# Moving the stores of the transposed probability blocks from the Pool queue to the SP and Activation queues

A Trainium2 kernel in raw Bass, reviewed for correctness before it was run.

## The reference

~~~python
import numpy as np
import jax
import jax.numpy as jnp
def _softmax(x, axis=-1):
    return jax.nn.softmax(x, axis=axis)
def _gelu(x):
    return jax.nn.gelu(x, approximate=True)
def _silu(x):
    return jax.nn.silu(x)
def _sigmoid(x):
    return jax.nn.sigmoid(x)
def _layernorm(x, axis=-1, eps=1e-05):
    m = jnp.mean(x, axis=axis, keepdims=True)
    v = jnp.var(x, axis=axis, keepdims=True)
    return (x - m) / jnp.sqrt(v + eps)
def _scatter_add(tgt, idx, src, axis=0):
    return tgt.at[idx].add(src)
def _segment_sum(src, seg, n):
    return jax.ops.segment_sum(src, seg, n)
kernel_name = 'mk_perceiver_d1_seqx_r4_6521ad'
def setup_inputs(seed: int=0):
    np.random.seed(seed)
    _w = jnp.asarray
    def _rec_inputs():
        import jax
        import jax.numpy as jnp
        _rk = jax.random.key(seed)
        x = -0.0005146 + 1 * jax.random.normal(jax.random.fold_in(_rk, 1), (2, 64, 256), jnp.float32)
        _lenS = 64 - jax.random.randint(jax.random.fold_in(_rk, 7), (2,), 0, max(1, 64 // 4) + 1, jnp.int32)
        _lenS2 = 1024 - jax.random.randint(jax.random.fold_in(_rk, 8), (2,), 0, max(1, 1024 // 4) + 1, jnp.int32)
        _ctx_1024P = jax.random.normal(jax.random.fold_in(_rk, 11), (2, 16, 256), jnp.float32)
        _ctx_1024c = jax.random.dirichlet(jax.random.fold_in(_rk, 511), 0.3 * jnp.ones((16,), jnp.float32), (2, 1024))
        _ctx_1024t = jnp.einsum('bsk,bkd->bsd', _ctx_1024c, _ctx_1024P)
        _ctx_1024t = _ctx_1024t * jax.lax.rsqrt(jnp.mean(jnp.square(_ctx_1024t)) + 1e-12) * 0.953939
        ctx_1024 = -0.000392918 + 0.999932 * (_ctx_1024t + 0.3 * jax.random.normal(jax.random.fold_in(_rk, 611), (2, 1024, 256), jnp.float32))
        _validS = jnp.arange(64)[None, :] < _lenS[:, None]
        _validS2 = jnp.arange(1024)[None, :] < _lenS2[:, None]
        _causal = jnp.tril(jnp.ones((64, 64), dtype=bool))
        mask_BxS2_bf1 = jnp.ones((2, 1024), dtype=bool)
        return (x, ctx_1024, mask_BxS2_bf1)
    x, ctx_1024, mask_BxS2_bf1 = _rec_inputs()
    def _L0_xattn_setup():
        import jax, jax.numpy as jnp
        import numpy as np
        DIM = 256
        DIM_LATENT = 256
        DIM_HEAD = 64
        HEADS = 16
        INNER = HEADS * DIM_HEAD
        def layernorm(x, g, b, eps=1e-05):
            m = jnp.mean(x, axis=-1, keepdims=True)
            v = jnp.mean((x - m) ** 2, axis=-1, keepdims=True)
            return (x - m) / jnp.sqrt(v + eps) * g + b
        def rmsnorm(x, gamma, eps=1e-08):
            n = jnp.linalg.norm(x, axis=-1, keepdims=True) * x.shape[-1] ** (-0.5)
            return x / jnp.maximum(n, eps) * gamma
        key = jax.random.key(seed)
        ks = jax.random.split(key, 8)
        b, n, m = (4, 1024, 128)
        x = jax.random.normal(ks[0], (b, n, DIM), dtype=jnp.float32)
        latents = jax.random.normal(ks[1], (b, m, DIM_LATENT), dtype=jnp.float32)
        mask = jnp.ones((b, n), dtype=bool)
        s = 0.02
        return {'x': x, 'latents': latents, 'mask': mask, 'ln_x_g': jnp.ones((DIM,), jnp.float32), 'ln_x_b': jnp.zeros((DIM,), jnp.float32), 'ln_l_g': jnp.ones((DIM_LATENT,), jnp.float32), 'ln_l_b': jnp.zeros((DIM_LATENT,), jnp.float32), 'qn_g': jnp.ones((DIM_HEAD,), jnp.float32), 'kn_g': jnp.ones((DIM_HEAD,), jnp.float32), 'Wq': jax.random.normal(ks[2], (DIM_LATENT, INNER), jnp.float32) * s, 'Wkv': jax.random.normal(ks[3], (DIM, 2 * INNER), jnp.float32) * s, 'Wout': jax.random.normal(ks[4], (INNER, DIM_LATENT), jnp.float32) * s, 'bout': jnp.zeros((DIM_LATENT,), jnp.float32)}
    _L0_xattn_all = _L0_xattn_setup()
    _L0_xattn_in = {k: v for k, v in _L0_xattn_all.items() if k in ('ln_x_g', 'ln_x_b', 'ln_l_g', 'ln_l_b', 'qn_g', 'kn_g', 'Wq', 'Wkv', 'Wout', 'bout')}
    del _L0_xattn_all
    def _L0_attn_setup():
        import jax, jax.numpy as jnp
        import numpy as np
        SEQ, BATCH, HIDDEN = (512, 2, 256)
        NUM_HEADS, HEAD_DIM = (16, 64)
        LN_EPS = 1e-06
        NEG_INF = -10000000000.0
        key = jax.random.key(seed)
        k1, k2, k3 = jax.random.split(key, 3)
        inputs_q = jax.random.normal(k1, (SEQ, BATCH, HIDDEN), dtype=jnp.float32)
        ln_scale = jnp.ones((HIDDEN,), dtype=jnp.float32)
        ln_bias = jnp.zeros((HIDDEN,), dtype=jnp.float32)
        qkv_kernel = jax.random.normal(k2, (HIDDEN, 3, NUM_HEADS * HEAD_DIM), dtype=jnp.float32) / np.sqrt(HIDDEN).astype(np.float32)
        out_kernel = jax.random.normal(k3, (NUM_HEADS * HEAD_DIM, HIDDEN), dtype=jnp.float32) / np.sqrt(NUM_HEADS * HEAD_DIM).astype(np.float32)
        return {'inputs_q': inputs_q, 'ln_scale': ln_scale, 'ln_bias': ln_bias, 'qkv_kernel': qkv_kernel, 'out_kernel': out_kernel}
    _L0_attn_all = _L0_attn_setup()
    _L0_attn_in = {k: v for k, v in _L0_attn_all.items() if k in ('ln_scale', 'ln_bias', 'qkv_kernel', 'out_kernel')}
    del _L0_attn_all
    def _L0_ffn_setup():
        import jax, jax.numpy as jnp
        import numpy as np
        LN_EPS = 1e-05
        def entmax15(z):
            z = z / 2.0
            z = z - jnp.max(z, axis=-1, keepdims=True)
            zs = -jnp.sort(-z, axis=-1)
            k = jnp.arange(1, z.shape[-1] + 1, dtype=z.dtype)
            mean = jnp.cumsum(zs, axis=-1) / k
            meansq = jnp.cumsum(zs * zs, axis=-1) / k
            ss = k * (meansq - jnp.square(mean))
            delta = (1.0 - ss) / k
            tau = mean - jnp.sqrt(jnp.clip(delta, 0.0))
            support = jnp.sum((tau <= zs).astype(jnp.int32), axis=-1, keepdims=True)
            tau_star = jnp.take_along_axis(tau, support - 1, axis=-1)
            return jnp.square(jnp.clip(z - tau_star, 0.0))
        def layernorm_noaffine(v):
            m = jnp.mean(v, axis=-1, keepdims=True)
            var = jnp.mean(jnp.square(v - m), axis=-1, keepdims=True)
            return (v - m) / jnp.sqrt(var + LN_EPS)
        def cp_mumoe(x, gate, Win, Wout):
            ones = jnp.ones(x.shape[:-1] + (1,), x.dtype)
            xb = jnp.concatenate([x, ones], axis=-1)
            z = jnp.einsum('btd,dr->btr', xb, Win) * gate
            return jnp.einsum('btr,or->bto', z, Wout)
        key = jax.random.key(seed)
        ks = jax.random.split(key, 8)
        B, T, D, O, D2, E, R = (8, 512, 256, 1024, 256, 16, 128)
        s = lambda k, shape, scale: jax.random.normal(k, shape, jnp.float32) * scale
        return {'x': s(ks[0], (B, T, D), 1.0), 'proj': s(ks[1], (D, E), D ** (-0.5)), 'C1': s(ks[2], (E, R), E ** (-0.5)), 'Win1': s(ks[3], (D + 1, R), D ** (-0.5)), 'Wout1': s(ks[4], (O, R), R ** (-0.5)), 'C2': s(ks[5], (E, R), E ** (-0.5)), 'Win2': s(ks[6], (O + 1, R), O ** (-0.5)), 'Wout2': s(ks[7], (D2, R), R ** (-0.5))}
    _L0_ffn_all = _L0_ffn_setup()
    _L0_ffn_in = {k: v for k, v in _L0_ffn_all.items() if k in ('proj', 'C1', 'Win1', 'Wout1', 'C2', 'Win2', 'Wout2')}
    del _L0_ffn_all
    return {'x': x, 'ctx_1024': ctx_1024, 'mask_BxS2_bf1': mask_BxS2_bf1, 'L0_xattn_ln_x_g': _L0_xattn_in['ln_x_g'], 'L0_xattn_ln_x_b': _L0_xattn_in['ln_x_b'], 'L0_xattn_ln_l_g': _L0_xattn_in['ln_l_g'], 'L0_xattn_ln_l_b': _L0_xattn_in['ln_l_b'], 'L0_xattn_qn_g': _L0_xattn_in['qn_g'], 'L0_xattn_kn_g': _L0_xattn_in['kn_g'], 'L0_xattn_Wq': _L0_xattn_in['Wq'], 'L0_xattn_Wkv': _L0_xattn_in['Wkv'], 'L0_xattn_Wout': _L0_xattn_in['Wout'], 'L0_xattn_bout': _L0_xattn_in['bout'], 'L0_attn_ln_scale': _L0_attn_in['ln_scale'], 'L0_attn_ln_bias': _L0_attn_in['ln_bias'], 'L0_attn_qkv_kernel': _L0_attn_in['qkv_kernel'], 'L0_attn_out_kernel': _L0_attn_in['out_kernel'], 'L0_ffn_proj': _L0_ffn_in['proj'], 'L0_ffn_C1': _L0_ffn_in['C1'], 'L0_ffn_Win1': _L0_ffn_in['Win1'], 'L0_ffn_Wout1': _L0_ffn_in['Wout1'], 'L0_ffn_C2': _L0_ffn_in['C2'], 'L0_ffn_Win2': _L0_ffn_in['Win2'], 'L0_ffn_Wout2': _L0_ffn_in['Wout2']}
def reference(x, ctx_1024, mask_BxS2_bf1, L0_xattn_ln_x_g, L0_xattn_ln_x_b, L0_xattn_ln_l_g, L0_xattn_ln_l_b, L0_xattn_qn_g, L0_xattn_kn_g, L0_xattn_Wq, L0_xattn_Wkv, L0_xattn_Wout, L0_xattn_bout, L0_attn_ln_scale, L0_attn_ln_bias, L0_attn_qkv_kernel, L0_attn_out_kernel, L0_ffn_proj, L0_ffn_C1, L0_ffn_Win1, L0_ffn_Wout1, L0_ffn_C2, L0_ffn_Win2, L0_ffn_Wout2):
    import jax
    import jax.numpy as jnp
    def _L0_xattn_ref(x, latents, mask, ln_x_g, ln_x_b, ln_l_g, ln_l_b, qn_g, kn_g, Wq, Wkv, Wout, bout):
        import jax, jax.numpy as jnp
        import numpy as np
        DIM = 256
        DIM_LATENT = 256
        DIM_HEAD = 64
        HEADS = 16
        INNER = HEADS * DIM_HEAD
        def layernorm(x, g, b, eps=1e-05):
            m = jnp.mean(x, axis=-1, keepdims=True)
            v = jnp.mean((x - m) ** 2, axis=-1, keepdims=True)
            return (x - m) / jnp.sqrt(v + eps) * g + b
        def rmsnorm(x, gamma, eps=1e-08):
            n = jnp.linalg.norm(x, axis=-1, keepdims=True) * x.shape[-1] ** (-0.5)
            return x / jnp.maximum(n, eps) * gamma
        b, n, _ = x.shape
        m = latents.shape[1]
        h, d = (HEADS, DIM_HEAD)
        scale = d ** (-0.5)
        xn = layernorm(x, ln_x_g, ln_x_b)
        ln = layernorm(latents, ln_l_g, ln_l_b)
        q = (ln @ Wq).reshape(b, m, h, d).transpose(0, 2, 1, 3)
        kv = jnp.concatenate([xn @ Wkv, ln @ Wkv], axis=1)
        kv = kv.reshape(b, n + m, 2, h, d)
        k = kv[:, :, 0].transpose(0, 2, 1, 3)
        v = kv[:, :, 1].transpose(0, 2, 1, 3)
        qn = rmsnorm(q, qn_g) * scale
        kn = rmsnorm(k, kn_g)
        sim = jnp.einsum('bhid,bhjd->bhij', qn, kn)
        max_neg = -jnp.finfo(sim.dtype).max
        padded_mask = jnp.concatenate([mask, jnp.ones((b, m), bool)], axis=1)
        sim = jnp.where(padded_mask[:, None, None, :], sim, max_neg)
        attn = jax.nn.softmax(sim.astype(jnp.float32), axis=-1).astype(sim.dtype)
        out = jnp.einsum('bhij,bhjd->bhid', attn, v)
        out = out.transpose(0, 2, 1, 3).reshape(b, m, h * d)
        return out @ Wout + bout
    def _L0_attn_ref(inputs_q, ln_scale, ln_bias, qkv_kernel, out_kernel):
        import jax, jax.numpy as jnp
        import numpy as np
        SEQ, BATCH, HIDDEN = (512, 2, 256)
        NUM_HEADS, HEAD_DIM = (16, 64)
        LN_EPS = 1e-06
        NEG_INF = -10000000000.0
        s, b, h = inputs_q.shape
        mu = jnp.mean(inputs_q, axis=-1, keepdims=True)
        var = jnp.mean(jnp.square(inputs_q - mu), axis=-1, keepdims=True)
        ln_out = (inputs_q - mu) * jax.lax.rsqrt(var + LN_EPS) * ln_scale + ln_bias
        qkv = jnp.einsum('sbh,htk->stbk', ln_out, qkv_kernel)
        q = qkv[:, 0].reshape(s, b, NUM_HEADS, HEAD_DIM)
        k = qkv[:, 1].reshape(s, b, NUM_HEADS, HEAD_DIM)
        v = qkv[:, 2].reshape(s, b, NUM_HEADS, HEAD_DIM)
        scale = 1.0 / np.sqrt(HEAD_DIM).astype(np.float32)
        logits = jnp.einsum('qbhd,kbhd->bhqk', q, k) * scale
        causal = jnp.tril(jnp.ones((s, s), dtype=bool))
        logits = jnp.where(causal[None, None], logits, jnp.asarray(NEG_INF, logits.dtype))
        attn = jax.nn.softmax(logits, axis=-1)
        ctx = jnp.einsum('bhqk,kbhd->qbhd', attn, v).reshape(s, b, NUM_HEADS * HEAD_DIM)
        return jnp.einsum('sbk,kh->sbh', ctx, out_kernel)
    def _L0_ffn_ref(x, proj, C1, Win1, Wout1, C2, Win2, Wout2):
        import jax, jax.numpy as jnp
        import numpy as np
        LN_EPS = 1e-05
        def entmax15(z):
            z = z / 2.0
            z = z - jnp.max(z, axis=-1, keepdims=True)
            zs = -jnp.sort(-z, axis=-1)
            k = jnp.arange(1, z.shape[-1] + 1, dtype=z.dtype)
            mean = jnp.cumsum(zs, axis=-1) / k
            meansq = jnp.cumsum(zs * zs, axis=-1) / k
            ss = k * (meansq - jnp.square(mean))
            delta = (1.0 - ss) / k
            tau = mean - jnp.sqrt(jnp.clip(delta, 0.0))
            support = jnp.sum((tau <= zs).astype(jnp.int32), axis=-1, keepdims=True)
            tau_star = jnp.take_along_axis(tau, support - 1, axis=-1)
            return jnp.square(jnp.clip(z - tau_star, 0.0))
        def layernorm_noaffine(v):
            m = jnp.mean(v, axis=-1, keepdims=True)
            var = jnp.mean(jnp.square(v - m), axis=-1, keepdims=True)
            return (v - m) / jnp.sqrt(var + LN_EPS)
        def cp_mumoe(x, gate, Win, Wout):
            ones = jnp.ones(x.shape[:-1] + (1,), x.dtype)
            xb = jnp.concatenate([x, ones], axis=-1)
            z = jnp.einsum('btd,dr->btr', xb, Win) * gate
            return jnp.einsum('btr,or->bto', z, Wout)
        a = entmax15(layernorm_noaffine(jnp.einsum('btd,de->bte', x, proj)))
        g1 = jnp.einsum('bte,er->btr', a, C1)
        h = cp_mumoe(x, g1, Win1, Wout1)
        h = jax.nn.gelu(h, approximate=False)
        g2 = jnp.einsum('bte,er->btr', a, C2)
        return cp_mumoe(h, g2, Win2, Wout2)
    x = x + _L0_xattn_ref(ctx_1024, _layernorm(x, axis=-1), mask_BxS2_bf1, L0_xattn_ln_x_g, L0_xattn_ln_x_b, L0_xattn_ln_l_g, L0_xattn_ln_l_b, L0_xattn_qn_g, L0_xattn_kn_g, L0_xattn_Wq, L0_xattn_Wkv, L0_xattn_Wout, L0_xattn_bout)
    x = x + _L0_attn_ref(_layernorm(x, axis=-1), L0_attn_ln_scale, L0_attn_ln_bias, L0_attn_qkv_kernel, L0_attn_out_kernel)
    x = x + _L0_ffn_ref(_layernorm(x, axis=-1), L0_ffn_proj, L0_ffn_C1, L0_ffn_Win1, L0_ffn_Wout1, L0_ffn_C2, L0_ffn_Win2, L0_ffn_Wout2)
    return x
_drawn_inputs = setup_inputs
def setup_inputs(seed=0):
    import zlib
    import numpy as np
    out = dict(_drawn_inputs(seed))
    spreads = {'L0_xattn_ln_x_g': (1.0, 0.6),
     'L0_xattn_ln_x_b': (0.0, 0.379),
     'L0_xattn_ln_l_g': (1.0, 0.6),
     'L0_xattn_ln_l_b': (0.0, 0.8),
     'L0_xattn_qn_g': (1.0, 0.6),
     'L0_xattn_kn_g': (1.0, 0.6),
     'L0_xattn_bout': (0.0, 0.1),
     'L0_attn_ln_scale': (1.0, 0.2),
     'L0_attn_ln_bias': (0.0, 0.1)}
    factors = {'L0_ffn_proj': 5.316,
     'L0_ffn_C1': 5.294,
     'L0_ffn_Win1': 5.576,
     'L0_ffn_Wout1': 5.562,
     'L0_ffn_C2': 4.936,
     'L0_ffn_Win2': 4.996,
     'L0_ffn_Wout2': 5.228}
    for name, (base, spread) in spreads.items():
        noise = np.random.default_rng([zlib.crc32(name.encode()), seed]).standard_normal(out[name].shape)
        drawn = base * np.exp(spread * noise) if base else spread * noise
        out[name] = jnp.asarray(drawn.astype(out[name].dtype))
    for name, factor in factors.items():
        out[name] = (out[name] * factor).astype(out[name].dtype)
    return out
~~~

## The kernel before

This version failed with a semaphore race:

~~~text
SemaphoreRace: Pool (I-472) increments semaphore 161:pb_stored from 16 to 32 and is not ordered after SP (I-155)'s wait for it >= 16, which can be met by Pool (I-468) (incremented it to 16) and also by this update: on hardware the wait may pass after either.
~~~

Parts that the change does not touch are left out, as marked.

~~~python
import math
from contextlib import ExitStack
import concourse.bass as bass
from concourse import mybir
F32 = mybir.dt.float32
F32R = mybir.dt.float32r
BF16 = mybir.dt.bfloat16
ACT = mybir.ActivationFunctionType
ALU = mybir.AluOpType
AX = mybir.AxisListType
P = 128
BIG = 3.0e38
def perceiver_layer(nc, x, ctx, mask, ln_x_g, ln_x_b, ln_l_g, ln_l_b, qn_g, kn_g, Wq, Wkv, Wout, bout,
                    ln_scale, ln_bias, qkv_kernel, out_kernel, proj, C1, Win1, Wout1, C2, Win2, Wout2, out):
    B, M, D = x.shape
    J = ctx.shape[1]
    INNER = Wq.shape[1]
    DH = qn_g.shape[0]
    H = INNER // DH
    DC = D // P
    G = H // 2
    NT = J // P
    KW = J + M
    NB = NT + 1
    TILES = B * NT + 1
    UNITS = B * G
    FA = B * NT // 2
    QI = 2
    LT = 4
    ITEMS_A = FA + 2
    ITEMS = TILES + 1
    BLOCKED = range(ITEMS_A + 1, ITEMS - 2)
    QD = P // 4
    SPREAD = G + 2
    R = C1.shape[1]
    E = proj.shape[1]
    O = Wout1.shape[0]
    OC = O // P
# ... lines 39 to 47 left out
    with ExitStack() as stack:
        def sb(name, shape, dt=F32):
            return stack.enter_context(nc.sbuf_tensor(name, shape, dt))
        def sem(name):
            return stack.enter_context(nc.semaphore(name))
        def shared(first, then):
            with nc.sbuf_tensor(*first) as a:
# ... lines 55 to 156 left out
        p_spread = nc.dram_tensor("p_spread", [UNITS - SPREAD, P, J], F32, kind="Internal").ap()
        p_blocks = [xnh_room[:, 0:NT // 2, :].rearrange("p k d -> p (k d)"),
                    xnl_room[:, NT // 2:NT, :].rearrange("p k d -> p (k d)")]
        p_back = [xnh_room[:, NT // 2:NT, :].rearrange("p k d -> p (k d)"),
                  xnl_room[:, 0:NT // 2, :].rearrange("p k d -> p (k d)")]
        def pt_count(u, c):
            return 3 * u + c + 1 if u < SPREAD else 3 * SPREAD + u - SPREAD + 1
        def split_count(u, c):
            return 3 * u + c + 1 if u < SPREAD else 3 * SPREAD + 2 * (u - SPREAD) + (2 if c == 2 else 1)
        def spread_blocks(ap):
            return ap.rearrange("p (i c r) -> p c i r", i=4, r=QD)
        def probs_rows(ap):
            return ap[:, 0:NT, :].rearrange("p c (i r) -> p c i r", i=4)
        spread = nc.dram_tensor("spread", [len(BLOCKED), P, J], F32, kind="Internal").ap()
# ... lines 171 to 180 left out
        banks = stack.enter_context(nc.psum_tensor("banks", [P, 8, 512], F32))
# ... lines 182 to 235 left out
        kq_landed = sem("kq_landed")
        pb_ready = sem("pb_ready")
        mh_ps = sem("mh_ps")
        pb_stored = sem("pb_stored")
        pq_landed = [sem("pq_landed0"), sem("pq_landed1")]
        qg_ready = sem("qg_ready")
# ... lines 242 to 346 left out
        def split_unit(u):
            return u <= SPREAD + 1 and u % G > 0
        def splits(u):
            return u - u // G
        def v2_bank(h):
            return banks[:, 6 + h, :].rearrange("p (g s i) -> p g s i", g=4, s=2)
        def t3_bank(u, c):
# ... lines 354 to 357 left out
            if u >= G and c == 2:
                return 2 if u < SPREAD else (0, 6)[u % 2]
            return 0 if c != 1 or u < G else 6
        def u_bank(u):
# ... lines 362 to 372 left out
        def _(sp):
# ... lines 374 to 376 left out
            for k in range(B * NT):
                if k >= 4:
                    sp.wait_ge(xg_ready, k - 3)
                if k == 4:
                    sp.wait_ge(xt_ps, 2)
                sp.dma_start(raw[:, k % 4, :], ctx_tiles[k]).then_inc(w_ctx[k % 4], 16)
                if k == 0:
                    sp.dma_start(wraw[:, :, 512:1024], wkv_v[:, :, 512:1024]).then_inc(w_k[1], 16)
                if k == 1:
                    sp.wait_ge(w_k[1], 16)
                    sp.dma_start(rows[:, 0, :], row(ln_x_g)).then_inc(w_rows, 16)
                    sp.dma_start(rows[:, 1, :], row(ln_x_b)).then_inc(w_rows, 16)
                if k == 2:
                    sp.dma_start(wq_sb, wq_v).then_inc(w_q, 16)
                if k == 3:
                    for b in range(B):
                        sp.dma_start(mask8[:, b, :], mask[b:b + 1, :].to_broadcast([P, J])).then_inc(w_mask, 16)
                    with nc.allow_non_contiguous_dma(reason="four gain columns"):
                        for i, g in enumerate((qn_g, kn_g)):
                            for h in range(2):
                                sp.dma_start(qg[h * DH:(h + 1) * DH, i:i + 1],
                                             g.rearrange("(d a) -> d a", a=1)).then_inc(w_gain, 16)
                if k == 12:
                    sp.dma_start(rows[:, 2, :], row(bout)).then_inc(w_bout, 16)
                if k == 10:
                    sp.wait_ge(ln_ready, 1)
                    for b in range(B):
                        for half in range(2):
                            sp.dma_start(lat2[half * M:(half + 1) * M, b, :], lnf[b * M:(b + 1) * M, :]).then_inc(w_lat, 16)
            for i in BLOCKED:
                sp.wait_ge(kb_ready, blocked(i + 1))
                sp.dma_start(spread[blocked(i)], keys_home(i)).then_inc(kb_stored, 16)
                sp.wait_ge(kb_stored, 16 * blocked(i + 1))
                for c in range(4):
                    sp.dma_start(keys_home(i)[c * QD:(c + 1) * QD, :].rearrange("a (i m) -> a i m", i=4),
                                 spread[blocked(i)][:, c * D:(c + 1) * D].rearrange("(i a) m -> a i m", i=4)
                                 ).then_inc(kq_landed, 16)
            sp.wait_ge(k_ps, 2 * ITEMS)
            sp.dma_start(wout_sb[:, :, :], wout_v).then_inc(w_tail["wout"], 16)
            sp.wait_ge(s_ps, G)
            sp.dma_start(qkv_sb, qkv_v).then_inc(w_tail["qkv"], 16)
            sp.dma_start(cw[0:E, 0:R], C1).then_inc(w_tail["c"], 16)
            sp.dma_start(cw[0:E, R:2 * R], C2).then_inc(w_tail["c"], 16)
            sp.dma_start(proj_sb, proj.rearrange("(c p) e -> p c e", p=P)).then_inc(w_tail["c"], 16)
            sp.wait_ge(kt_ps, 2 * by_matmul(ITEMS))
            sp.wait_ge(kb_ready, blocked(ITEMS))
            sp.dma_start(win2_sb, Win2[0:O, :].rearrange("(c p) r -> p c r", p=P)).then_inc(w_tail["ffn_b"], 16)
            sp.wait_ge(xt_ps, TILES)
            sp.wait_ge(xnl_ready, B * NT)
            sp.dma_start(win1_sb, Win1[0:D, :].rearrange("(c p) r -> p c r", p=P)).then_inc(w_tail["ffn_b"], 16)
            sp.dma_start(outk_sb[:, :, 0:D], outk_v).then_inc(w_tail["outk"], 16)
            with nc.allow_non_contiguous_dma(reason="two bias columns"):
                sp.dma_start(bcols[:, 0:1], Win1[D:D + 1, :].rearrange("a r -> r a")).then_inc(w_tail["bias"], 16)
                sp.dma_start(bcols[:, 1:2], Win2[O:O + 1, :].rearrange("a r -> r a")).then_inc(w_tail["bias"], 16)
            sp.dma_start(rows[:, 0, :], row(ln_scale)).then_inc(w_tail["rows2"], 16)
            sp.dma_start(rows[:, 1, :], row(ln_bias)).then_inc(w_tail["rows2"], 16)
            for u in range(SPREAD, UNITS):
                n = u - SPREAD
                sp.wait_ge(pb_stored, 16 * (n + 1))
                if n >= 2:
                    sp.wait_ge(ptl_ready, split_count(u - 2, 0))
                for c in range(4):
                    sp.dma_start(p_back[n % 2][c * QD:(c + 1) * QD, :].rearrange("a (i m) -> a i m", i=4),
                                 p_spread[n][:, c * D:(c + 1) * D].rearrange("(i a) m -> a i m", i=4)
                                 ).then_inc(pq_landed[n % 2], 16)
            for q in range(4):
                sp.dma_start(wout1_sb[32 * q:32 * q + 32, :].rearrange("p (c r) -> p c r", r=32),
                             Wout1[:, 32 * q:32 * q + 32].rearrange("(c p) r -> p c r", p=32)).then_inc(w_tail["ffn_a"], 16)
            for q in range(4):
                sp.dma_start(wout2_sb[32 * q:32 * q + 32, :].rearrange("p (c r) -> p c r", r=32),
                             Wout2[:, 32 * q:32 * q + 32].rearrange("(c p) r -> p c r", p=32)).then_inc(w_tail["ffn_a"], 16)
            sp.wait_ge(out_ready, 1)
            sp.dma_start(out_rows, tail["fo"]).then_inc(stored, 16)
            sp.wait_ge(stored, 16)
        @block.gpsimd
        def _(pool):
            own = [0]
            def link(ins):
                own[0] += 1
                ins.then_inc(pchain, 1)
                pool.wait_ge(pchain, own[0])
            def rsqrt_var(mean_var, var_eps, dst, eps, scale=1.0):
                link(nc.gpsimd.tensor_scalar(var_eps, mean_var[:, 1:2], scale, eps, ALU.mult, ALU.add))
                return nc.gpsimd.tensor_tensor(dst, var_eps, mhalf[:, 0:1], ALU.pow)
            def tile_rstd(k):
                pool.wait_ge(mv_ready, k + 1)
                last = rsqrt_var(mv[:, k % 4, :], ve[:, k % 4:k % 4 + 1], rstd[:, k % 4:k % 4 + 1], 1e-5)
                if centered_by_act(k):
                    link(last)
                    last = nc.gpsimd.tensor_scalar(nmr[:, k % 4:k % 4 + 1], mv[:, k % 4, 0:1], -1.0, rstd[:, k % 4:k % 4 + 1],
                                                   ALU.mult, ALU.mult)
                last.then_inc(rstd_ready, 1)
            def norm_scale(k):
                wait_centered(pool, k)
                if k == 0:
                    pool.wait_ge(w_rows, 32)
                else:
                    pool.wait_ge(xn_ready, k)
                nc.gpsimd.tensor_tensor(xg[:, :], raw[:, k % 4, :], rows[:, 0, :], ALU.mult).then_inc(xg_ready, 1)
            def norm_shift(k):
                pool.wait_ge(xg_ready, k + 1)
                if k >= 2:
                    pool.wait_ge(xt_ps, k)
                    pool.wait_ge(xnl_ready, k - 1)
                nc.gpsimd.tensor_tensor(xn[:, k % 2, :], xg[:, :], rows[:, 1, :], ALU.add).then_inc(xn_ready, 1)
            def context_low(k):
                pool.wait_ge(xnh_ready, k + 1)
                nc.gpsimd.tensor_tensor(xnl[:, k, :], xn[:, k % 2, :], xnh[:, k, :].bitcast(F32),
                                        ALU.subtract).then_inc(xnl_ready, 1)
            def latents_twice(u):
                pool.wait_ge(exp_ready, u + 1)
                nc.gpsimd.tensor_copy(sp2[:, u % 2, KW:KW + M], sp2[:, u % 2, J:KW]).then_inc(twice_ready, 1)
            link(nc.gpsimd.memset(mhalf, -0.5))
            link(nc.gpsimd.memset(ident[:, :], 0.0))
            nc.gpsimd.affine_select(out=ident[:, :], in_=ident[:, :], compare_op=ALU.not_equal, fill=1.0, base=0,
                                    pattern=[[-1, P]], channel_multiplier=1).then_inc(consts, 1)
            nc.gpsimd.memset(lat_eps, 1e-10).then_inc(eps_ready, 1)
            nc.gpsimd.memset(mcol, -BIG)
            nc.gpsimd.memset(qbd[:, :, :], 0.0).then_inc(zeroed, 1)
            tile_rstd(0)
            nc.gpsimd.memset(mbias[:, :, J:KW], 0.0)
            tile_rstd(1)
            norm_scale(0)
            norm_shift(0)
            for i in range(ITEMS):
                if i > ITEMS_A:
                    pool.wait_ge(n2_ready, i + 1)
                    nc.gpsimd.tensor_tensor(rn[:, i % 2, :], n2[:, i % 2, :], mhalf, ALU.pow).then_inc(rnp_ready, 1)
                if i == ITEMS_A:
                    pool.wait_ge(lnh_ready, 1)
                    wait_centered(pool, i + 1)
                    pool.wait_ge(xn_ready, i + 1)
                    nc.gpsimd.tensor_tensor(lnhl[M:P, :, :], lat2[M:P], lnhl[M:P, :, :].bitcast(F32),
                                            ALU.subtract).then_inc(lns_ready, 1)
                    pool.wait_ge(lns_ready, 1)
                if i >= ITEMS_A:
                    latents_twice(i - ITEMS_A)
                if i == 2:
                    context_low(1)
                if i + 1 < B * NT:
                    norm_scale(i + 1)
                if 2 < i <= B * NT:
                    context_low(i - 1)
                if i < 2:
                    norm_shift(i + 1)
                    tile_rstd(i + 2)
                    if i == 0:
                        context_low(0)
                    continue
                if 3 < i and i + 2 < B * NT:
                    tile_rstd(i + 2)
                if i + 1 < B * NT:
                    norm_shift(i + 1)
                if i == 2:
                    tile_rstd(4)
                    tile_rstd(5)
                if i == 3:
                    pool.wait_ge(w_gain, 64)
                    link(nc.gpsimd.tensor_tensor(qg[:, 2:3], qg[:, 0:1], qg[:, 1:2], ALU.mult))
                    nc.gpsimd.tensor_scalar(qg[:, 3:4], qg[:, 2:3], DH ** -0.5, 0.0, ALU.mult, ALU.add).then_inc(qg_ready, 1)
            def store_blocks(u):
                n = u - SPREAD
                pool.wait_ge(pb_ready, n + 1)
                pool.dma_start(p_spread[n], p_blocks[n % 2]).then_inc(pb_stored, 16)
            for u in range(ITEMS - ITEMS_A, UNITS):
                latents_twice(u)
                if u >= SPREAD:
                    store_blocks(u)
            pool.wait_ge(w_bout, 16)
            nc.gpsimd.tensor_tensor(xb[:, :], xb[:, :], rows[:, 2, :], ALU.add).then_inc(xb_ready, 1)
            nc.gpsimd.memset(l_eps, 1e-11).then_inc(ks_ready, 1)
            nc.gpsimd.iota(kk, pattern=[[1, E]], base=1, channel_multiplier=0,
                           allow_small_or_imprecise_dtypes=True).then_inc(ks_ready, 1)
            pool.wait_ge(t_mv, 2)
            rsqrt_var(t_mvv, t_ve, t_rstd, 1e-5).then_inc(t_rs, 1)
            link(nc.gpsimd.tensor_scalar(e_eps, t_ve, 4e-5, 0.0, ALU.mult, ALU.add))
            pool.wait_ge(t_mv, 3)
            nc.gpsimd.tensor_scalar(e_ve, e_mv[:, 1:2], 4.0, e_eps, ALU.mult, ALU.add).then_inc(e_ve_ready, 1)
            pool.wait_ge(e_ve_ready, 1)
            nc.gpsimd.tensor_tensor(e_rstd, e_ve, mhalf[:, 0:1], ALU.pow).then_inc(t_rs, 1)
            pool.wait_ge(t_rs, 1)
            pool.wait_ge(f_ready, DC)
            nc.gpsimd.tensor_scalar(tail["t1"], tail["t0"], t_rstd, 0.0, ALU.mult, ALU.add).then_inc(t1_ready, 1)
        @block.scalar
        def _(act):
            act.dma_start(wraw[:, :, 0:512], wkv_v[:, :, 0:512]).then_inc(w_k[0], 16)
            for i, v in enumerate((ln_x_g, ln_x_b)):
                act.dma_start(*gain_rows(2 + i, v)).then_inc(w_cols, 16)
            def xt_high(n):
                act.wait_ge(xt_ps, n + 1)
                if n >= 2:
                    act.wait_ge(k_ps, 2 * item(n - 2) + 2)
                nc.scalar.activation(xth[:, n % 2, :, :], banks[:, t1_bank(n), t1_at(n):t1_at(n) + D].rearrange("p (c r) -> p c r", c=DC),
                                     ACT.Copy).then_inc(xth_ready, 1)
            def tile_center(k):
                act.wait_ge(rstd_ready, k + 1)
                nc.scalar.activation(raw[:, k % 4, :], raw[:, k % 4, :], ACT.Identity, bias=nmr[:, k % 4:k % 4 + 1],
                                     scale=rstd[:, k % 4:k % 4 + 1]).then_inc(xhat_act, 1)
            def scaled(dst, n):
                for c in range(DC):
                    g = 2 * DC * n + c
                    last = nc.scalar.activation(dst[:, c, :], banks[:, t1_bank(n), c * P:(c + 1) * P], ACT.Identity,
                                                bias=gcols[:, g + DC:g + DC + 1], scale=gcols[:, g:g + 1])
                return last
            def mask_bias(b, half):
                cols = slice(half * J // 2, (half + 1) * J // 2)
                nc.scalar.activation(mbias[:, b, cols], mask8[:, b, cols], ACT.Identity, bias=mcol,
                                     scale=BIG).then_inc(mask_ready, 1)
            def context_high(k):
                act.wait_ge(xn_ready, k + 1)
                nc.scalar.activation(xnh[:, k, :], xn[:, k % 2, :], ACT.Copy).then_inc(xnh_ready, 1)
            def squares(i, h):
                act.wait_ge(k_ps, 2 * i + h + 1)
                if i - 2 in BLOCKED:
                    act.wait_ge(kb_ready, blocked(i - 1))
                elif i >= 2:
                    act.wait_ge(kt_ps, 2 * by_matmul(i - 1))
                nc.scalar.activation(sk[:, i % 2, h * 512:(h + 1) * 512], banks[:, k_bank(i, h), :],
                                     ACT.Square).then_inc(sq_ready, 1)
            def keys_out(i, h):
                act.wait_ge(kt_ps, 2 * by_matmul(i) + h + 1)
                bank = banks[:, t2_bank(i, h), :]
                n = tile(i)
                if i == QI:
                    ins = nc.scalar.activation(qT[:, h, :], bank, ACT.Copy)
                elif n == 0:
                    ins = nc.scalar.activation(knT[:, :, 4 * h:4 * h + 4, J:KW],
                                               bank.rearrange("p (g b i) -> p b g i", g=4, b=B), ACT.Copy)
                else:
                    b, t = divmod(n - 1, NT)
                    if n == FA + 1 and h == 0:
                        act.wait_ge(lns_ready, 1)
                    if b == 0:
                        ins = nc.scalar.activation(knT[:, 0, 4 * h:4 * h + 4, t * P:(t + 1) * P],
                                                   bank.rearrange("p (g j) -> p g j", g=4), ACT.Copy)
                    else:
                        home = keys_home(i).rearrange("p (i g r) -> p g i r", i=4, r=QD)
                        ins = nc.scalar.activation(home[:, 4 * h:4 * h + 4], bank.rearrange("p (g i r) -> p g i r", g=4, i=4),
                                                   ACT.Copy)
                ins.then_inc(kt_ready, 1)
            def queries(h, e):
                act.wait_ge(kt_ready, 2 * QI + h + 1)
                act.wait_ge(qg_ready, 1)
                act.wait_ge(zeroed, 1)
                pairs = qbd[:, :, :].rearrange("p (b g) i -> p b g i", b=B)
                e0, e1 = e * DH, (e + 1) * DH
                nc.scalar.activation(pairs[e0:e1, :, 4 * h:4 * h + 4, e * M:(e + 1) * M],
                                     qT[e0:e1, h, :].rearrange("p (g b i) -> p b g i", g=4, b=B), ACT.Copy,
                                     scale=qg[e0:e1, 3:4]).then_inc(qbd_ready, 1)
            def exponentials(u):
                act.wait_ge(max_ready, u + 1)
                nc.scalar.activation(sp2[:, u % 2, 0:KW], sp2[:, u % 2, 0:KW], ACT.Exp, bias=nmax[:, u:u + 1], scale=-1.0,
                                     accum_out=rsum[:, u:u + 1]).then_inc(exp_ready, 1)
            def unit_high(u):
                b, g = divmod(u, G)
                act.wait_ge(kt_ready, 2 * (ITEMS_A if b == 0 else by_matmul(ITEMS)))
                if b == 1:
                    act.wait_ge(kq_landed, 64 * blocked(ITEMS))
                act.wait_ge(qbd_ready, 4)
                if u == 1:
                    act.wait_ge(wk_lo, 2)
                else:
                    act.wait_ge(s_ps, u - 1)
                nc.scalar.activation(qh[:, u % 2, :], qbd[:, u, :], ACT.Copy)
                nc.scalar.activation(as_keys(kh[:, u % 2, :], b), keys_of(knT, b, g, 0, J), ACT.Copy).then_inc(kh_ready, 1)
            def probs_high(u, c):
                j0, j1 = T3[c]
                act.wait_ge(pt_ps, pt_count(u, c))
                act.wait_ge(u_ps, u)
                nc.scalar.activation(pth[:, j0:j1, :], banks[:, t3_bank(u, c), 0:(j1 - j0) * P].rearrange(
                    "p (j r) -> p j r", j=j1 - j0), ACT.Copy).then_inc(pth_ready, 1)
            def spread_high(u):
                n = u - SPREAD
                act.wait_ge(pq_landed[n % 2], 64 * (n // 2 + 1))
                if u == SPREAD:
                    act.wait_ge(u_ps, u)
                else:
                    act.wait_ge(mh_ps, n)
                    act.wait_ge(ptl_ready, split_count(u - 1, 0))
                nc.scalar.activation(probs_rows(pth), spread_blocks(p_back[n % 2]), ACT.Copy).then_inc(pth_ready, 1)
            def mix_out(u):
                act.wait_ge(u_ps, u + 1)
                act.wait_ge(rinv_ready, u + 1)
                act.wait_ge(ut_ps, u)
                for cols in ((slice(0, P), slice(P, D)) if u == UNITS - 1 else (slice(0, D),)):
                    nc.scalar.activation(un[:, cols], banks[:, u_bank(u), cols], ACT.Copy,
                                         scale=rinv[:, u:u + 1]).then_inc(un_ready, 1)
            def mixT_out(u):
                if u == UNITS - 1:
                    act.wait_ge(utl_ps, 1)
                    act.wait_ge(o_ps, u)
                    nc.scalar.activation(uT[:, 0, :], banks[:, 3, 0:P], ACT.Copy).then_inc(ut_ready, 1)
                    return
                act.wait_ge(ut_ps, u + 1)
                act.wait_ge(o_ps, u)
                nc.scalar.activation(uT[:, :, :], banks[:, u_bank(u), D:2 * D].rearrange("p (c r) -> p c r", c=DC),
                                     ACT.Copy).then_inc(ut_ready, 1)
            def heads_out(u):
                b, g = divmod(u, G)
                act.wait_ge(o_ps, u + 1)
                for h in range(1 if u == UNITS - 1 else 2):
                    last = nc.scalar.activation(oT[h * DH:(h + 1) * DH, g, b * M:(b + 1) * M],
                                                banks[h * DH:(h + 1) * DH, u_bank(u), h * M:(h + 1) * M], ACT.Copy)
                last.then_inc(o_ready, 1)
            def wk_high(h):
                act.wait_ge(w_k[h], 16)
                cols = slice(h * 512, (h + 1) * 512)
                nc.scalar.activation(wkh[:, :, cols], wraw[:, :, cols], ACT.Copy).then_inc(wk_hi, 1)
            act.wait_ge(ones_ready, 1)
            nc.scalar.activation(warm[:, 1:2], warm[:, 0:1], ACT.Sqrt)
            act.wait_ge(eps_ready, 1)
            act.wait_ge(lat_mv, 1)
            nc.scalar.activation(lve, lmv[:, 1:2], ACT.Sqrt, bias=lat_eps, scale=1.0 + 1e-5).then_inc(lat_sd, 1)
            act.wait_ge(w_k[0], 16)
            nc.scalar.activation(wkh[:, 0, 0:512], wraw[:, 0, 0:512], ACT.Copy).then_inc(wk_hi, 1)
            act.wait_ge(cols_ps, 1)
            nc.scalar.activation(gcols, banks[:, 6, 0:4 * DC], ACT.Copy).then_inc(cols_ready, 1)
            act.wait_ge(cols_ready, 1)
            act.wait_ge(xt_ps, 1)
            scaled(xth[:, 0], 0).then_inc(xth_ready, 1)
            scaled(lnTf, 0).then_inc(lnT_ready, 1)
            wk_high(1)
            squares(0, 0)
            act.wait_ge(xt_ps, 2)
            scaled(xth[:, 1], 1).then_inc(xth_ready, 1)
            squares(0, 1)
            scaled(x0Tf, 1).then_inc(x0T_ready, 1)
            for i in range(ITEMS_A):
                if i >= 2:
                    keys_out(i - 2, 0)
                    keys_out(i - 2, 1)
                if i == 5:
                    act.dma_start(wv[:, :, :], wkv_v[:, :, INNER:2 * INNER]).then_inc(w_v, 16)
                if i > 0:
                    squares(i, 0)
                    squares(i, 1)
                    if 4 <= i < 8:
                        queries(*divmod(i - 4, 2))
                    context_high(i)
# ... lines 716 to 751 left out
                    mix_out(u - 1)
                probs_high(u, 0)
                if u > 0:
                    mixT_out(u - 1)
                if i not in BLOCKED:
                    keys_out(i, 0)
                    keys_out(i, 1)
                if u > 0:
                    xt_high(tile(i + 1))
                probs_high(u, 1)
                if u > 0:
                    heads_out(u - 1)
                if u == 0:
                    context_high(ITEMS_A)
                else:
                    squares(i + 1, 0)
                    squares(i + 1, 1)
                if u in (2, 3):
                    mask_bias(1, u == 3)
                probs_high(u, 2)
                if i + 1 < B * NT:
                    context_high(i + 1)
                if split_unit(u + 2):
                    unit_high(u + 2)
                exponentials(u + 1)
            u = G - 1
            mix_out(u - 1)
            probs_high(u, 0)
            mixT_out(u - 1)
            keys_out(ITEMS - 1, 0)
            keys_out(ITEMS - 1, 1)
            probs_high(u, 1)
            heads_out(u - 1)
            unit_high(G + 1)
            probs_high(u, 2)
            unit_high(G + 2)
            exponentials(G)
            mix_out(G - 1)
            probs_high(G, 0)
            mixT_out(G - 1)
            probs_high(G, 1)
            exponentials(G + 1)
            probs_high(G, 2)
            heads_out(G - 1)
            exponentials(G + 2)
            unit_high(G + 3)
            mix_out(G)
            probs_high(G + 1, 0)
            probs_high(G + 1, 1)
            mixT_out(G)
            probs_high(G + 1, 2)
            heads_out(G)
            exponentials(G + 3)
            mix_out(G + 1)
            spread_high(SPREAD)
            exponentials(G + 4)
            mixT_out(G + 1)
            probs_high(SPREAD, 2)
            heads_out(G + 1)
            exponentials(G + 5)
            for u in range(SPREAD + 1, UNITS):
                if u - 2 > SPREAD:
                    mixT_out(u - 2)
                spread_high(u)
                mix_out(u - 1)
                if u - 2 >= SPREAD:
                    heads_out(u - 2)
                probs_high(u, 2)
                if u == SPREAD + 1:
                    mixT_out(u - 1)
                if u + 3 < UNITS:
                    exponentials(u + 3)
            mixT_out(UNITS - 2)
            heads_out(UNITS - 2)
            nc.scalar.activation(warm[:, 1:2], warm[:, 0:1], ACT.Sqrt)
            mix_out(UNITS - 1)
            mixT_out(UNITS - 1)
            heads_out(UNITS - 1)
            act.wait_ge(ks_ready, 2)
            act.wait_ge(t_mv, 1)
            nc.scalar.activation(l_sd, t_mvv[:, 1:2], ACT.Sqrt, bias=l_eps, scale=1.0 + 1e-6).then_inc(l_sd_ready, 1)
            act.wait_ge(hT_ps, 1)
            act.wait_ge(s_ps, UNITS)
            nc.scalar.activation(hT3[:, 0, 0:2, :], banks[:, 1, 0:P].rearrange("p (s i) -> p s i", s=2),
                                 ACT.Copy).then_inc(hT_ready, 1)
            nc.scalar.activation(warm[:, 1:2], warm[:, 0:1], ACT.Sigmoid)
            act.wait_ge(q2_ps, 1)
            nc.scalar.activation(tail["q2"], banks[:, 4, :], ACT.Copy).then_inc(q2_ready, 1)
            def values_out(h):
                act.wait_ge(v2_ps, h + 1)
                nc.scalar.activation(cT4[:, 4 * h:4 * h + 4, 0, :], v2_bank(h)[:, :, 0, :], ACT.Copy).then_inc(v2_ready, 1)
            def weights_out(h):
                act.wait_ge(dl_ps, h + 1)
                nc.scalar.activation(tail["w1"][:, h * 4 * M:(h + 1) * 4 * M], banks[:, 3 if h == 0 else 0, 0:4 * M],
                                     ACT.Sigmoid, scale=DH ** -0.5).then_inc(w_ready, 1)
            values_out(0)
            weights_out(0)
            weights_out(1)
            values_out(1)
            nc.scalar.activation(warm[:, 1:2], warm[:, 0:1], ACT.Sqrt)
            for c in range(DC):
                act.wait_ge(fT_ps, c + 1)
                nc.scalar.activation(hT[:, c, :], banks[:, (0, 4)[c], 0:P], ACT.Copy).then_inc(fT_ready, 1)
            act.wait_ge(delta_ready, 1)
            nc.scalar.activation(cs2, cs2, ACT.Sqrt).then_inc(root_ready, 1)
            act.wait_ge(fT_ps, DC + 1)
            nc.scalar.activation(tail["hg"][:, 0:D], banks[:, 6, 0:D], ACT.Copy).then_inc(fT_ready, 1)
            act.wait_ge(z1_ps, 1)
            act.wait_ge(w_tail["bias"], 32)
            nc.scalar.activation(tail["z1"], banks[:, 3, 0:P], ACT.Identity, bias=bcols[:, 0:1]).then_inc(z1_ready, 1)
            act.wait_ge(aT_ps, 1)
            nc.scalar.activation(tail["aT"][0:E, :], banks[0:E, 4, 0:P], ACT.Square).then_inc(aT_ready, 1)
            nc.scalar.activation(warm[:, 1:2], warm[:, 0:1], ACT.Gelu)
            act.wait_ge(g_ps, 2)
            nc.scalar.activation(tail["zg"], banks[:, 6, 0:P], ACT.Copy).then_inc(g_ready, 1)
            for h in range(2):
                act.wait_ge(h1_ps, h + 1)
                nc.scalar.activation(tail["hg"][:, h * 512:(h + 1) * 512], banks[:, h, :], ACT.Gelu).then_inc(h1_ready, 1)
        @block.vector
        def _(dve):
            own = [0]
            def link(ins):
                own[0] += 1
                ins.then_inc(dchain, 1)
# ... lines 876 to 954 left out
            def prob_blocks(u):
                dve.wait_ge(exp_ready, u + 1)
                n = u - SPREAD
                if n < 2:
                    dve.wait_ge(u_ps, G)
                else:
                    dve.wait_ge(pb_stored, 16 * (n - 1))
                nc.vector.transpose(p_blocks[n % 2].rearrange("p (j c r) -> p c j r", j=4, r=QD),
                                    sp2[:, u % 2, 0:J].rearrange("p (c j r) -> p c j r", c=NT, r=QD)).then_inc(pb_ready, 1)
            def out_means(j):
                dve.wait_ge(w_tail["outk"], 16)
# ... lines 966 to 1098 left out
            logits_max(G + 4)
            spread_low(SPREAD)
            prob_blocks(G + 4)
            probs_low(SPREAD, 2)
            logits_max(G + 5)
            inverse_sum(G + 4)
            prob_blocks(G + 5)
            inverse_sum(G + 5)
            for u in range(SPREAD + 1, UNITS):
                spread_low(u)
                probs_low(u, 2)
# ... lines 1110 to 1223 left out
        def _(pe):
# ... lines 1225 to 1332 left out
            def probs_transposed(u, c):
# ... lines 1334 to 1345 left out
                if u == G - 1:
# ... lines 1347 to 1350 left out
                    else:
                        pe.wait_ge(ptl_ready, 3 * u + 1)
                elif u >= SPREAD:
                    pe.wait_ge(ptl_ready, split_count(u - 2, 2) if u > SPREAD + 1 else split_count(SPREAD - 1, u - SPREAD))
                elif u > G:
                    pe.wait_ge(ptl_ready, split_count(u - 1, c))
# ... lines 1357 to 1518 left out
            mix_transposed(G + 1)
            mix_high(SPREAD)
            values(G + 1)
            for u in range(SPREAD + 1, UNITS):
                mix_low(u - 1)
                mix_latents(u - 1)
                if u - 2 >= SPREAD:
                    values(u - 2)
                if u + 1 < UNITS:
# ... lines 1528 to 1632 left out
_NAMES = ["x", "ctx_1024", "mask_BxS2_bf1", "L0_xattn_ln_x_g", "L0_xattn_ln_x_b", "L0_xattn_ln_l_g", "L0_xattn_ln_l_b",
# ... lines 1634 to 1636 left out
def kernel(**inputs):
# ... lines 1638 to 1642 left out
    for name in _NAMES:
# ... lines 1644 to 1647 left out
        args.append(nc.dram_tensor(f"in_{name}", a.shape, mybir.dt.from_np(a.dtype), kind="ExternalInput").ap())
    shape = np.shape(inputs["x"])
    args.append(nc.dram_tensor("out_0", shape, F32, kind="ExternalOutput").ap())
# ... lines 1651 to 1654 left out
~~~

## The change

The probability blocks of units 10 to 15 go out to `p_spread` in DRAM and come back rearranged into `p_back`. The change takes the outgoing stores off the Pool queue. SP issues the first two itself, right before it waits on `pb_stored`, and the Activation engine issues the other four at points after it has read earlier rearranged blocks. This is meant to order each increment of `pb_stored` against the waits on it, to leave Pool with only its small copies, and to use hardware descriptor generation for the stores.

~~~diff
--- before.py
+++ after.py
@@ -431,8 +431,11 @@
             sp.dma_start(rows[:, 0, :], row(ln_scale)).then_inc(w_tail["rows2"], 16)
             sp.dma_start(rows[:, 1, :], row(ln_bias)).then_inc(w_tail["rows2"], 16)
             for u in range(SPREAD, UNITS):
                 n = u - SPREAD
+                if n < 2:
+                    sp.wait_ge(pb_ready, n + 1)
+                    sp.dma_start(p_spread[n], p_blocks[n]).then_inc(pb_stored, 16)
                 sp.wait_ge(pb_stored, 16 * (n + 1))
                 if n >= 2:
                     sp.wait_ge(ptl_ready, split_count(u - 2, 0))
                 for c in range(4):
@@ -533,16 +536,10 @@
                 if i == 3:
                     pool.wait_ge(w_gain, 64)
                     link(nc.gpsimd.tensor_tensor(qg[:, 2:3], qg[:, 0:1], qg[:, 1:2], ALU.mult))
                     nc.gpsimd.tensor_scalar(qg[:, 3:4], qg[:, 2:3], DH ** -0.5, 0.0, ALU.mult, ALU.add).then_inc(qg_ready, 1)
-            def store_blocks(u):
-                n = u - SPREAD
-                pool.wait_ge(pb_ready, n + 1)
-                pool.dma_start(p_spread[n], p_blocks[n % 2]).then_inc(pb_stored, 16)
             for u in range(ITEMS - ITEMS_A, UNITS):
                 latents_twice(u)
-                if u >= SPREAD:
-                    store_blocks(u)
             pool.wait_ge(w_bout, 16)
             nc.gpsimd.tensor_tensor(xb[:, :], xb[:, :], rows[:, 2, :], ALU.add).then_inc(xb_ready, 1)
             nc.gpsimd.memset(l_eps, 1e-11).then_inc(ks_ready, 1)
             nc.gpsimd.iota(kk, pattern=[[1, E]], base=1, channel_multiplier=0,
@@ -653,8 +650,12 @@
                 else:
                     act.wait_ge(mh_ps, n)
                     act.wait_ge(ptl_ready, split_count(u - 1, 0))
                 nc.scalar.activation(probs_rows(pth), spread_blocks(p_back[n % 2]), ACT.Copy).then_inc(pth_ready, 1)
+            def store_blocks(u):
+                n = u - SPREAD
+                act.wait_ge(pb_ready, n + 1)
+                act.dma_start(p_spread[n], p_blocks[n % 2]).then_inc(pb_stored, 16)
             def mix_out(u):
                 act.wait_ge(u_ps, u + 1)
                 act.wait_ge(rinv_ready, u + 1)
                 act.wait_ge(ut_ps, u)
@@ -806,15 +807,18 @@
             spread_high(SPREAD)
             exponentials(G + 4)
             mixT_out(G + 1)
             probs_high(SPREAD, 2)
+            store_blocks(G + 4)
             heads_out(G + 1)
             exponentials(G + 5)
             for u in range(SPREAD + 1, UNITS):
                 if u - 2 > SPREAD:
                     mixT_out(u - 2)
                 spread_high(u)
                 mix_out(u - 1)
+                if u + 2 < UNITS:
+                    store_blocks(u + 2)
                 if u - 2 >= SPREAD:
                     heads_out(u - 2)
                 probs_high(u, 2)
                 if u == SPREAD + 1:
~~~

## The check

The check is the build for the chip, then a run in the instruction-level simulator with its race detector on. The run must end, and the outputs must be finite and agree with the reference within bounds. The ways it can end:

A. it passes
B. a data race: two accesses to the same memory (SBUF, PSUM or DRAM) that nothing orders, a PSUM bank conflict among them
C. a semaphore race: a wait that different increments can meet, or an increment or clear that is not ordered with a wait and can change what the wait sees
D. deadlock or hang: instructions wait on each other for ever, whether the build finds the cycle, the simulator stops, or the run times out
E. NaN or inf turns up in an output or on the way
F. wrong values: finite, but they differ from the reference by more than the check allows
G. a read of memory that was never written or still holds another tile's data, or an access out of bounds
H. the build refuses the kernel: no space, an operand or instruction that the hardware rules do not allow, or a check of the builder such as low-precision accumulation
I. the chip stops the program with an error

## The review, before the run

Numbers: G = 8, UNITS = 16 and SPREAD = 10, so n = u - 10 runs from 0 to 5. SP stores n = 0 and 1. ACT stores n = 2 by `store_blocks(G + 4)` and n = 3, 4, 5 in trips u = 11, 12, 13 (`if u + 2 < UNITS`). That makes six stores and a final count of 96, which matches SP's last wait, `16 * (n + 1)` = 96. No store is lost or doubled.

**`pb_stored`, the semaphore of the earlier failure.** It is one counter, raised by 16 per store. Its waiters are SP (`sp.wait_ge(pb_stored, 16 * (n + 1))`) and DVE (`dve.wait_ge(pb_stored, 16 * (n - 1))` for n >= 2).

- Store 1 against SP's wait for 16: closed. SP issues store 1 only after passing that wait.
- Store 2 (32 to 48, ACT) against SP's wait for 32. Before the store, ACT has passed `pq_landed[0] >= 64` in `spread_high(SPREAD)`. That follows only SP's wait for 16. Its own `pb_ready >= 3` follows `prob_blocks(12)`, where DVE waited for `pb_stored >= 16`, again only store 0.
- What would prove that SP passed 32 is `pq_landed[1] >= 64`. ACT takes that wait in `spread_high(SPREAD + 1)`, after `store_blocks(G + 4)` in program order.
- DVE reaches `prob_blocks(G + 4)` right after `spread_low(SPREAD)`, before `spread_low(SPREAD + 1)`. No visible wait on that path concerns block 1.

So stores 1 and 2 can be in flight together on different queues. With store 0 done the count is 16, and either store takes it to 32. SP's wait for 32 can then pass on store 2 while `p_spread[1]` is incomplete. DVE's wait for 32 in `prob_blocks(13)` can pass the same way while store 1 still reads `p_blocks[1]`. This is the reported pattern one step later.

The loop repeats the shortfall. Store 3 in trip u = 11 follows `pq_landed[1] >= 64`, hence SP's wait for 32, but it must not overtake SP's wait for 48. Proof of that arrives with `spread_high(12)`, one trip later. Stores 4 and 5 lag likewise. Sharing the ACT queue does not help. The Trainium skill's page "DMA: Bandwidth & Descriptors" says that DMA completion is not FIFO per issuing engine, and the earlier report rejected two Pool stores from one queue.

**Deadlock: checked.** `store_blocks(12)` needs `prob_blocks(12)`, which needs `exponentials(12)` and `spread_high(10)`; both come earlier on ACT. `store_blocks(13)` needs `exponentials(13)`, issued before the loop, and store 1 from SP. `store_blocks(14)` needs `exponentials(14)` from the end of trip 11 and store 2. No cycle is visible.

**`pb_ready`: safe.** DVE alone raises it, and the thresholds n + 1 match.

**Buffers.** `p_blocks[n % 2]` is rewritten after a wait meant for store n - 2. The threshold is right; its meaning fails only through the race above. Each `p_spread[n]` is written once. Refilling `p_back` still waits on `ptl_ready`, as before.

**Pool: safe.** Without the stores, `latents_twice` keeps its `exp_ready` wait and writes `KW:KW + M`. The transposes into blocks read `0:J`.

**Build.** HWDGE cannot cast. `p_blocks` and `p_back` are views of the same two rooms, and SP already copied from F32 `p_spread` into `p_back`, so dtypes agree. Shapes are unchanged and `p_blocks[n]` on SP has n < 2.

**Numerics.** The arithmetic is unchanged.

Least trusted place: `store_blocks(G + 4)` on ACT ahead of `spread_high(SPREAD + 1)`, against SP's wait for 32. Only an ordering in omitted code could rescue it.

A 0.07, B 0.03, C 0.86, D 0.02, E 0.00, F 0.01, G 0.00, H 0.01, I 0.00

Forecast: C

## The result

The version failed with a semaphore race.

~~~text
SemaphoreRace: Activation (I-1088) increments semaphore 161:pb_stored from 32 to 48 and is not ordered after SP (I-164)'s wait for it >= 32, which can be met by SP (I-162) (incremented it to 32) and also by this update: on hardware the wait may pass after either.
~~~

## The repair

A later version passed the same check. Against the failing version:

~~~diff
--- before.py
+++ after.py
@@ -230,19 +230,19 @@
         rnp_ready = sem("rnp_ready")
         kn_ready = sem("kn_ready")
         kt_ps = sem("kt_ps")
         kt_ready = sem("kt_ready")
         kb_ready = sem("kb_ready")
         kb_stored = sem("kb_stored")
         kq_landed = sem("kq_landed")
         pb_ready = sem("pb_ready")
         mh_ps = sem("mh_ps")
-        pb_stored = sem("pb_stored")
+        pb_stored = [sem(f"pb_stored{n}") for n in range(UNITS - SPREAD)]
         pq_landed = [sem("pq_landed0"), sem("pq_landed1")]
         qg_ready = sem("qg_ready")
         qbd_ready = sem("qbd_ready")
         s_ps = sem("s_ps")
         kh_ready = sem("kh_ready")
         kl_ready = sem("kl_ready")
         max_ready = sem("max_ready")
         exp_ready = sem("exp_ready")
         twice_ready = sem("twice_ready")
@@ -428,20 +428,20 @@
             with nc.allow_non_contiguous_dma(reason="two bias columns"):
                 sp.dma_start(bcols[:, 0:1], Win1[D:D + 1, :].rearrange("a r -> r a")).then_inc(w_tail["bias"], 16)
                 sp.dma_start(bcols[:, 1:2], Win2[O:O + 1, :].rearrange("a r -> r a")).then_inc(w_tail["bias"], 16)
             sp.dma_start(rows[:, 0, :], row(ln_scale)).then_inc(w_tail["rows2"], 16)
             sp.dma_start(rows[:, 1, :], row(ln_bias)).then_inc(w_tail["rows2"], 16)
             for u in range(SPREAD, UNITS):
                 n = u - SPREAD
                 if n < 2:
                     sp.wait_ge(pb_ready, n + 1)
-                    sp.dma_start(p_spread[n], p_blocks[n]).then_inc(pb_stored, 16)
-                sp.wait_ge(pb_stored, 16 * (n + 1))
+                    sp.dma_start(p_spread[n], p_blocks[n]).then_inc(pb_stored[n], 16)
+                sp.wait_ge(pb_stored[n], 16)
                 if n >= 2:
                     sp.wait_ge(ptl_ready, split_count(u - 2, 0))
                 for c in range(4):
                     sp.dma_start(p_back[n % 2][c * QD:(c + 1) * QD, :].rearrange("a (i m) -> a i m", i=4),
                                  p_spread[n][:, c * D:(c + 1) * D].rearrange("(i a) m -> a i m", i=4)
                                  ).then_inc(pq_landed[n % 2], 16)
             for q in range(4):
                 sp.dma_start(wout1_sb[32 * q:32 * q + 32, :].rearrange("p (c r) -> p c r", r=32),
                              Wout1[:, 32 * q:32 * q + 32].rearrange("(c p) r -> p c r", p=32)).then_inc(w_tail["ffn_a"], 16)
@@ -648,19 +648,19 @@
                 if u == SPREAD:
                     act.wait_ge(u_ps, u)
                 else:
                     act.wait_ge(mh_ps, n)
                     act.wait_ge(ptl_ready, split_count(u - 1, 0))
                 nc.scalar.activation(probs_rows(pth), spread_blocks(p_back[n % 2]), ACT.Copy).then_inc(pth_ready, 1)
             def store_blocks(u):
                 n = u - SPREAD
                 act.wait_ge(pb_ready, n + 1)
-                act.dma_start(p_spread[n], p_blocks[n % 2]).then_inc(pb_stored, 16)
+                act.dma_start(p_spread[n], p_blocks[n % 2]).then_inc(pb_stored[n], 16)
             def mix_out(u):
                 act.wait_ge(u_ps, u + 1)
                 act.wait_ge(rinv_ready, u + 1)
                 act.wait_ge(ut_ps, u)
                 for cols in ((slice(0, P), slice(P, D)) if u == UNITS - 1 else (slice(0, D),)):
                     nc.scalar.activation(un[:, cols], banks[:, u_bank(u), cols], ACT.Copy,
                                          scale=rinv[:, u:u + 1]).then_inc(un_ready, 1)
             def mixT_out(u):
                 if u == UNITS - 1:
@@ -956,19 +956,19 @@
                 dve.wait_ge(u_ps, u)
                 nc.vector.tensor_tensor(probs_rows(ptl), spread_blocks(p_back[u % 2]), probs_rows(pth).bitcast(F32),
                                         ALU.subtract).then_inc(ptl_ready, 1)
             def prob_blocks(u):
                 dve.wait_ge(exp_ready, u + 1)
                 n = u - SPREAD
                 if n < 2:
                     dve.wait_ge(u_ps, G)
                 else:
-                    dve.wait_ge(pb_stored, 16 * (n - 1))
+                    dve.wait_ge(pb_stored[n - 2], 16)
                 nc.vector.transpose(p_blocks[n % 2].rearrange("p (j c r) -> p c j r", j=4, r=QD),
                                     sp2[:, u % 2, 0:J].rearrange("p (c j r) -> p c j r", c=NT, r=QD)).then_inc(pb_ready, 1)
             def out_means(j):
                 dve.wait_ge(w_tail["outk"], 16)
                 mark(nc.vector.tensor_reduce(omean[:, j:j + 2], outk_sb[:, j:j + 2, 0:D], AX.X, ALU.add))
             def unit_low(u):
                 b, g = divmod(u, G)
                 dve.wait_ge(kh_ready, splits(u))
                 if u > 2:
~~~

## Why

`pb_stored` is one counter that receives six stores of 16 each, and its waits take a count to mean that one particular store has landed. SP waits with `sp.wait_ge(pb_stored, 16 * (n + 1))`, and DVE waits with `dve.wait_ge(pb_stored, 16 * (n - 1))`. Those counts name a store only if no later store can add to the counter before the stores they count have landed.

The change closes the pair in the first report. Store 1 now stands on SP behind SP's own wait for 16. It leaves the next pair open.

The instructions in the new message can be placed by counting.
- SP waits for 32 only in the trip n = 1, so I-164 is that wait.
- I-162, which brought the count to 32, is SP's second store, store 1.
- The Activation update from 32 to 48 is store 2, issued by `store_blocks(G + 4)`. Store 3 is excluded. It follows `spread_high(SPREAD + 1)`, whose wait on `pq_landed[1]` for 64 is met only by copies that SP issues after its wait for 32.

Before store 2, Activation has passed two relevant waits.
- In `spread_high(SPREAD)` it waits for `pq_landed[0]`, which proves only that SP passed its wait for 16.
- In `store_blocks` it waits for `pb_ready` to reach 3. This proves that DVE ran `prob_blocks(G + 4)`, where DVE's own wait is for 16.

Neither says that SP has passed 32. So this order is allowed:
1. Store 0 lands and the count is 16.
2. SP issues store 1, and Activation issues store 2.
3. Store 2 lands first, and the count is 32.
4. SP passes its wait for 32 and reads `p_spread[1]`, which store 1 has not finished writing.

In the simulated run store 1 came first. The checker objects because nothing forces that.

By the code, DVE's wait for 32 in `prob_blocks(G + 5)` has the same weakness: store 2 can meet it while store 1 still reads `p_blocks[1]`. Stores 3, 4 and 5 likewise stand one trip ahead of the proof that SP passed 48, 64 and 80. The result prints one report, which shows neither.

The repair makes `pb_stored` a list of one semaphore per store. Store n raises `pb_stored[n]`, SP waits on `pb_stored[n]`, and DVE waits on `pb_stored[n - 2]`. Each semaphore is raised by exactly one store, so a wait for 16 can be met by nothing else. This cures the fault: stores may still overlap, but SP and DVE now wait for the store they depend on.

Every changed line of the repair belongs to this cure. The placement of the stores on SP and Activation stays as the failing version had it, so the move off Pool was neither the fault nor enough as a remedy.

Two semaphores chosen by `n % 2` look sufficient on the visible chains, because store n + 2 follows SP's and DVE's waits for store n (not run). Whether the checker would also have reported DVE's waits, or the later stores, is not settled.

## On a chip

Yes, it could do harm: SP could copy back a block of `p_spread` that has not fully landed, and DVE could overwrite a block that a store is still reading, giving wrong probabilities with no error. The Trainium skill's page "DMA: Bandwidth & Descriptors" says that two DMAs in flight on one semaphore can fill each other's count, and records stale data seen on trn2 from this. Whether the timing of this kernel would produce it is not run on a chip.

## The review in hindsight

The forecast was right, and so was the place: the review named `store_blocks(G + 4)` against SP's wait for 32, which is the pair in the message.

The deciding step was to ask, for that store, which wait on Activation proves that SP passed 32. The answer was "`pq_landed[1] >= 64`", taken in `spread_high(SPREAD + 1)` "after `store_blocks(G + 4)` in program order". It also followed the other route, through `pb_ready` to DVE's wait for 16, and found only store 0 there.

One sentence is narrower than it could be: "either store takes it to 32". A DMA's increment arrives in parts, one from each DMA engine taking part, so parts of both stores together can also reach 32 while neither is complete. This strengthens the finding and does not alter it.

## What to carry to other kernels

When several DMAs raise one semaphore and a wait takes a count to mean a particular one of them, find for each later DMA the wait that proves the earlier waiter has already passed, or that the DMAs it counts have landed. Moving DMAs to another queue does not by itself supply that proof, and closing the reported pair may leave the next count open, so repeat the check for every count up to the last. In the passing version each store has a semaphore of its own, so no other store can meet a wait on it; a semaphore that later transfers raise again needs the same check.
